# A change to a kernel

A Trainium2 kernel in Tile for eight cores. Each change is traced through the code before it is run; then its result is given, and at the end why.

## The inputs

From the reference program:

~~~python
kernel_name = 'mk_adj_preln_d1_adj_256_38f256'
_drawn_inputs = setup_float32
def setup_float32(seed: int = 0):
    np.random.seed(seed)
    _w = jnp.asarray
    def _rec_inputs():
        import jax
        import jax.numpy as jnp
        _gk = jax.random.key(0)
        x = -0.0005207 + 1.001 * jax.random.normal(jax.random.fold_in(_gk, 1), (8192, 256), jnp.float32)
        _w = (1.0 + jnp.arange(8192, dtype=jnp.float32)) ** -0.5
        _w = _w / _w.mean()
        _pij = jnp.clip(0.000488281 * _w[:, None] * _w[None, :], 0.0, 1.0)
        _a = jax.random.uniform(jax.random.fold_in(_gk, 2), (8192, 8192)) < _pij
        _a = jnp.logical_or(_a, jnp.eye(8192, dtype=bool))
        _af = _a.astype(jnp.float32)
        adj = _af
        return x, adj
    x, adj = _rec_inputs()
    def _L0_gnn_setup():
        import jax, jax.numpy as jnp
        import numpy as np
        N = 8192
        F = 256
        NEG_INF = -9000000000000000.0
        ALPHA = 0.2
        THRESH = 1e-06
        key = jax.random.key(0)
        k1, k2, k3, k4 = jax.random.split(key, 4)
        x = jax.random.normal(k1, (N, F), jnp.float32)
        h0 = jax.random.normal(k2, (N, F), jnp.float32)
        limit = float(np.sqrt(6.0 / (2 * F + 1)) * 1.414)
        a = jax.random.uniform(k3, (2 * F, 1), jnp.float32, -limit, limit)
        temp = jnp.zeros((5,), jnp.float32)
        adj = jax.random.bernoulli(k4, 0.005, (N, N)).astype(jnp.float32)
        adj = jnp.maximum(adj, jnp.eye(N, dtype=jnp.float32))
        return {'x': x, 'h0': h0, 'a': a, 'temp': temp, 'adj': adj, 'l': 1}
    _L0_gnn_all = _L0_gnn_setup()
    _L0_gnn_in = {k: v for k, v in _L0_gnn_all.items() if k in ('h0', 'a', 'temp', )}
    del _L0_gnn_all
    return {
        "x": x,
        "adj": adj,
        "L0_gnn_h0": _L0_gnn_in["h0"],
        "L0_gnn_a": _L0_gnn_in["a"],
        "L0_gnn_temp": _L0_gnn_in["temp"],
    }
def setup_float32(seed=0):
    import zlib
    import numpy as np
    out = dict(_drawn_inputs(seed))
    spreads = {'L0_gnn_temp': (0.0, 0.8)}
    factors = {}
    for name, (base, spread) in spreads.items():
        noise = np.random.default_rng([zlib.crc32(name.encode()), seed]).standard_normal(out[name].shape)
        drawn = base * np.exp(spread * noise) if base else spread * noise
        out[name] = jnp.asarray(drawn.astype(out[name].dtype))
    for name, factor in factors.items():
        out[name] = (out[name] * factor).astype(out[name].dtype)
    return out
def setup_inputs():
    return {k: jnp.asarray(v).astype(jnp.bfloat16) for k, v in setup_float32(0).items()}
~~~

## The kernel

This version passes the check below.

~~~python
from contextlib import ExitStack
import numpy as np
import ml_dtypes
from concourse import mybir
BF = mybir.dt.bfloat16
F32 = mybir.dt.float32
A = mybir.AluOpType
AF = mybir.ActivationFunctionType
NA = 3
THRESH = 1e-6
EPS = 1e-5
POOL_G = (1, 3)
def input_shard_spec():
    c8 = ("core_a", "core_b", "hbm")
    return {"adj": (c8, None), "x": (c8, None), "L0_gnn_h0": (c8, None)}
def kernel(tc, ins, outs):
    nc = tc.nc
    adj, x, h0 = ins["adj"], ins["x"], ins["L0_gnn_h0"]
    a_in, temp = ins["L0_gnn_a"], ins["L0_gnn_temp"]
    out = outs[0]
    groups = [list(range(8))]
    p = np.arange(128)
    ident_d = nc.inline_tensor(np.eye(128).astype(ml_dtypes.bfloat16), name="c_ident")
    jm = np.zeros((128, 132), np.float32)
    jm[:, :128] = (p[:, None] % 32 == p[None, :] % 32)
    jm[:, 128:] = (p[:, None] // 32 == np.arange(4)[None, :])
    jm_d = nc.inline_tensor(jm, name="c_jm")
    adjv = adj.rearrange("(qi pb ii par) (R q c) -> par pb q ii qi R c", qi=4, pb=4, ii=32, par=2, R=8, q=4)
    def rows(t):
        return t.rearrange("(q pb jj par) f -> q jj pb (par f)", q=4, pb=4, jj=32, par=2)
    xv, h0v = rows(x), rows(h0)
    outv = out.rearrange("(R q pb jj par) f -> par pb q jj R f", R=8, q=4, pb=4, jj=32, par=2)
    xs = ExitStack()
    with tc.sbuf_pool(name="p0", bufs=1) as p0, tc.sbuf_pool(name="pw", bufs=1) as pw, tc.sbuf_pool(name="pm", bufs=1) as pm:
        hm = p0.tile([128, 8, 257], BF, name="hm")
        featA = p0.tile([128, 8, NA, 256], BF, name="featA")
        sm = p0.tile([128, 64], F32, name="sm")
        coe, Ds, invD = sm[:, 0:5], sm[:, 8:16], sm[:, 16:24]
        c2p, hc1, k0, nc3, gam = (sm[:, i:i + 1] for i in range(24, 29))
        c1c = sm[:, 1:2]
        kap, fs = sm[:, 32:40], sm[:, 40:48]
        DT = p0.tile([128, 8, 2], F32, name="DT")
        D2 = p0.tile([128, 8, 8], BF, name="D2")
        ucol = p0.tile([128, 8, 4], F32, name="ucol")
        c32 = p0.tile([128, 2], F32, name="c32")
        s2sb = p0.tile([128, 128], F32, name="s2sb")
        zz = p0.tile([128, 8, 5], F32, name="zz")
        Wt = [pw.tile([128, 32, 128, 2], BF, name=f"W{b}", offset=b * 16384) for b in range(8)]
        hoff = 7 * 16384
        O_ST, O_MX, O_H = 0, 12288, 20480 + 1024
        O_R = O_H + 32896
        O_SQ = O_R + 4096
        def ht(shape, dt, name, off):
            return pw.tile(shape, dt, name=name, offset=hoff + off)
        h_all = pm.tile([128, 8, 8, 257], BF, name="h_all", offset=O_H)
        r_row = pm.tile([128, 8, 256], BF, name="r_row", offset=O_R)
        rr = r_row[:].rearrange("p R c -> p (R c)")
        with tc.psum_pool(name="acc", bufs=2) as accp, tc.psum_pool(name="s2p", bufs=2) as s2p:
            with tc.collective(replica_groups=groups, shared_outs=[r_row[:], h_all[:], featA[:]], sems=4) as c1:
                xt = ht([128, 4, 2, 256], BF, "xt", 0)
                for q in range(4):
                    eng = nc.sync if q % 2 == 0 else nc.scalar
                    eng.dma_start(out=xt[32 * q:32 * q + 32].rearrange("p pb par f -> p pb (par f)"), in_=xv[q])
                ident = ht([128, 128], BF, "ident", 12288)
                nc.gpsimd.dma_start(ident[:], ident_d[:])
                jt = ht([128, 132], F32, "jt", 12288 + 256)
                nc.gpsimd.dma_start(jt[:], jm_d[:])
                a_sb = ht([128, 4], BF, "a_sb", 13120)
                nc.gpsimd.dma_start(a_sb[:], a_in.rearrange("(w p) o -> p (w o)", w=4, p=128))
                tb = ht([128, 5], BF, "tb", 13152)
                nc.gpsimd.dma_start(tb[:], temp[:].partition_broadcast(128))
                nc.vector.memset(c32[:, 0:1], 1.0 / 32)
                nc.vector.memset(c32[:, 1:2], EPS)
                h = ht([128, 8, 256], BF, "h", 4096)
                stats = ht([128, 8, 6], F32, "stats", 13184)
                mv = ht([128, 8, 2], F32, "mv", 13376)
                rstd = ht([128, 8], F32, "rstd", 13440)
                nmr = ht([128, 8], F32, "nmr", 13472)
                for k in range(8):
                    nc.vector.bn_stats(stats[:, k], xt[:, k % 4, k // 4])
                    nc.vector.bn_aggr(mv[:, k], stats[:, k])
                nc.scalar.activation(rstd[:], mv[:, :, 1], AF.Ln, bias=c32[:, 1:2])
                nc.scalar.activation(rstd[:], rstd[:], AF.Exp, scale=-0.5)
                nc.vector.scalar_tensor_tensor(nmr[:], mv[:, :, 0], -1.0, rstd[:], A.mult, A.mult)
                for k in range(8):
                    if k >= 4:
                        nc.scalar.activation(h[:, k], xt[:, k % 4, k // 4], AF.Relu, scale=rstd[:, k:k + 1], bias=nmr[:, k:k + 1])
                    else:
                        nc.vector.tensor_scalar(h[:, k], xt[:, k % 4, k // 4], mv[:, k, 0:1], rstd[:, k:k + 1], A.subtract, A.mult)
                nc.vector.tensor_scalar(h[:, 0:4], h[:, 0:4], 0.0, None, A.max)
                hT = ht([128, 2, 8, 128], BF, "hT", 8192)
                with tc.psum_pool(name="hps", bufs=1) as hps:
                    for fc in range(2):
                        tp = hps.tile([128, 8, 128], BF, name=f"tp{fc}")
                        for k in range(8):
                            nc.tensor.transpose(tp[:, k], h[:, k, fc * 128:(fc + 1) * 128], ident[:])
                        if fc == 0:
                            nc.vector.tensor_copy(hT[:, fc], tp[:])
                        else:
                            nc.scalar.copy(hT[:, fc], tp[:])
                    rps = hps.tile([128, 256], F32, name="rps")
                    fu = hps.tile([128, 48], F32, name="fu")
                    hTq = hT[:].rearrange("f c (par pb) (q jj) -> f c q pb jj par", par=2, q=4)
                    for q in range(4):
                        for fc in range(2):
                            nc.tensor.matmul(
                                rps[32 * q:32 * q + 32, :],
                                a_sb[:, 2 + fc:3 + fc].broadcast_to([128, 32]),
                                hTq[:, fc, q],
                                start=(fc == 0), stop=(fc == 1),
                            )
                    rmine = ht([128, 256], BF, "rmine", 13504)
                    nc.scalar.activation(rmine[:], rps[:], AF.Exp, scale=0.8)
                    c1.remote_dma_broadcast_einops(r_row[:], rmine[:], remote_sem=c1.sems[0], repeat="R p c -> S p R c")
                    c1.wait_inc(c1.sems[0], 16, acquire=[r_row[:]])
                    fps = fu[:, 0:16].rearrange("p (k w) -> p k w", w=2)
                    for k in range(8):
                        for fc in range(2):
                            nc.tensor.matmul(fps[:, k], hT[:, fc, k], a_sb[:, fc::2], start=(fc == 0), stop=(fc == 1))
                    fsb = ht([128, 8, 2], F32, "fsb", 14016)
                    nc.vector.tensor_copy(fsb[:], fps)
                    mk = ht([128, 8, 4], F32, "mk", 14080)
                    nc.vector.tensor_tensor(
                        mk[:], fsb[:, :, 0:1].broadcast_to([128, 8, 4]),
                        jt[:, 128:132].unsqueeze(1).broadcast_to([128, 8, 4]), A.mult,
                    )
                    ups = fu[:, 16:48]
                    nc.tensor.matmul(ups, jt[:, 0:128], mk[:].rearrange("p a b -> p (a b)"), start=True, stop=True)
                    nc.scalar.activation(ucol[:].rearrange("p a b -> p (a b)"), ups, AF.Exp, scale=-0.8)
                    D = Ds
                    nc.scalar.activation(D, fsb[:, :, 1], AF.Exp, scale=0.2)
                    nc.vector.tensor_copy(hm[:, :, 256], D)
                    for k in range(8):
                        nc.scalar.activation(hm[:, k, 0:256], h[:, k], AF.Copy, scale=D[:, k:k + 1])
                    for hh in range(2):
                        c1.remote_dma_broadcast_einops(
                            h_all[:, :, 4 * hh:4 * hh + 4], hm[:, 4 * hh:4 * hh + 4],
                            remote_sem=c1.sems[1 + hh], repeat="R p k f -> S p R k f",
                        )
                        c1.wait_inc(c1.sems[1 + hh], 16, acquire=[h_all[:, :, 4 * hh:4 * hh + 4]])
                    nc.scalar.activation(invD, fsb[:, :, 1], AF.Exp, scale=-0.2)
                    nc.scalar.activation(coe, tb[:], AF.Exp, scale=-1.0)
                    nc.vector.tensor_scalar(coe, coe, 1.0, None, A.add)
                    nc.vector.reciprocal(coe, coe)
                    c0c, c2c, c3c = sm[:, 0:1], sm[:, 2:3], sm[:, 3:4]
                    nc.vector.tensor_scalar(c2p, c2c, -1.0, 1.0, A.mult, A.add)
                    nc.vector.tensor_scalar(hc1, c1c, 0.5, None, A.mult)
                    nc.vector.tensor_scalar(nc3, c3c, -1.0, None, A.mult)
                    omc1 = sm[:, 29:30]
                    nc.vector.tensor_scalar(omc1, c1c, -1.0, 1.0, A.mult, A.add)
                    nc.vector.tensor_tensor(k0, omc1, c0c, A.mult)
                    nc.vector.tensor_tensor(gam, omc1, k0, A.subtract)
                    nc.vector.tensor_scalar(DT[:, :, 0], D, THRESH, None, A.mult)
                    nc.vector.tensor_scalar(DT[:, :, 1], D, -THRESH, None, A.mult)
                for hh in range(2):
                    nc.scalar.activation(D2[:, :, 4 * hh:4 * hh + 4], h_all[:, :, 4 * hh:4 * hh + 4, 256], AF.Square)
                ph2p = xs.enter_context(tc.psum_pool(name="ph2", bufs=1))
                for b in range(8):
                    par_i, pb_i = b // 4, b % 4
                    W = Wt[b]
                    Wf = W[:].rearrange("p k i t -> p k (i t)").bitcast(F32)
                    halves = ((0, 1024), (1024, 2048)) if b == 0 else ((0, 2048),)
                    sts = []
                    for g in range(4):
                        n = 4 * b + g
                        st = pm.tile([128, 2048], BF, name=f"st{n % 3}", offset=O_ST + 4096 * (n % 3))
                        for q in range(4):
                            nc.sync.dma_start(out=st[32 * q:32 * q + 32].rearrange("p (R c) -> p R c", R=8), in_=adjv[par_i, pb_i, q][:, g])
                        mx = pm.tile([128, 2048], BF, name=f"mx{n % 2}", offset=O_MX + 4096 * (n % 2))
                        eng = nc.gpsimd if g in POOL_G else nc.vector
                        for lo, hi in halves:
                            nc.vector.tensor_scalar(mx[:, lo:hi], rr[:, lo:hi], ucol[:, b, g:g + 1], None, A.max)
                            eng.tensor_tensor(st[:, lo:hi], st[:, lo:hi], mx[:, lo:hi], A.mult)
                            nc.vector.transpose(
                                Wf[:, lo // 64:hi // 64, 32 * g:32 * g + 32],
                                st[:, lo:hi].bitcast(F32).rearrange("p (k j) -> p k j", j=32),
                            )
                    acc = accp.tile([128, 257], F32, name="acc")
                    n = 0
                    for R in range(8):
                        for par in range(2):
                            for pb in range(4):
                                nc.tensor.matmul(
                                    acc[:], W[:, 4 * R + pb, :, par], h_all[:, R, 4 * par + pb, :],
                                    start=(n == 0), stop=(n == 63),
                                )
                                n += 1
                    s2 = s2p.tile([128, 132], F32, name="s2")
                    nr = 1 if b == 6 else 4
                    for r0 in range(0, 8, nr):
                        i = (r0 // nr) % 2
                        if b == 6:
                            sq = pm.tile([128, 4 * nr, 128, 2], BF, name=f"sqs{i}", offset=O_SQ + 2048 * i)
                        elif b == 7:
                            sq = pm.tile([128, 4 * nr, 128, 2], BF, name=f"sqe{i}", offset=8192 * i)
                        else:
                            sq = ht([128, 4 * nr, 128, 2], BF, f"sq{i}", 8192 * i)
                        nc.scalar.activation(sq[:], W[:, 4 * r0:4 * r0 + 4 * nr], AF.Square)
                        for R in range(r0, r0 + nr):
                            for par in range(2):
                                for pb in range(4):
                                    nc.tensor.matmul(
                                        s2[32 * pb:32 * pb + 32, 0:128],
                                        D2[:, R, 4 * par + pb:4 * par + pb + 1].broadcast_to([128, 32]),
                                        sq[:, 4 * (R - r0) + pb, :, par],
                                        start=(R == 0 and par == 0), stop=(R == 7 and par == 1),
                                    )
                    nc.scalar.copy(s2sb[:], s2[:, 0:128])
                    nc.tensor.matmul(s2[:, 128:129], s2sb[:], c32[:, 0:1], start=True, stop=True, skip_group_check=True)
                    zr, S2n, cD, tm, zD = (zz[:, b, i:i + 1] for i in range(5))
                    nc.vector.reciprocal(zr, acc[:, 256:257])
                    nc.vector.tensor_scalar(S2n, s2[:, 128:129], zr, zr, A.mult, A.mult)
                    nc.gpsimd.tensor_scalar(cD, S2n, -0.5, c2p, A.mult, A.add)
                    nc.gpsimd.tensor_tensor(zD, zr, Ds[:, b:b + 1], A.mult)
                    ft = acc[:, 0:256]
                    hb = hm[:, b, 0:256]
                    nc.scalar.activation(hb, hb, AF.Copy, scale=cD)
                    nc.vector.scalar_tensor_tensor(ft, acc[:, 0:256], zD, hb, A.mult, A.add)
                    nc.vector.tensor_scalar(hb, ft, DT[:, b, 0:1], DT[:, b, 1:2], A.min, A.max)
                    nc.vector.tensor_tensor(hb, ft, hb, A.subtract)
                    nc.gpsimd.tensor_scalar(tm, S2n, hc1, k0, A.mult, A.add)
                    nc.gpsimd.tensor_tensor(kap[:, b:b + 1], tm, invD[:, b:b + 1], A.mult)
                    nc.gpsimd.tensor_scalar(tm, tm, nc3, c1c, A.mult, A.add)
                    nc.gpsimd.tensor_tensor(fs[:, b:b + 1], tm, zr, A.mult)
                    if b == NA - 1:
                        c1.remote_dma_broadcast_einops(featA[:], hm[:, 0:NA, 0:256], remote_sem=c1.sems[3], repeat="R p k f -> S p R k f")
                        c1.wait_inc(c1.sems[3], 16, acquire=[featA[:]])
            NB = 8 - NA
            featB = pm.tile([128, 8, NB, 256], BF, name="featB", offset=0)
            with tc.collective(replica_groups=groups, shared_outs=[featB[:]], sems=1) as c2:
                c2.remote_dma_broadcast_einops(featB[:], hm[:, NA:8, 0:256], remote_sem=c2.sems[0], repeat="R p k f -> S p R k f")
                c2.wait_inc(c2.sems[0], 16, acquire=[featB[:]])
            og = [pm.tile([128, 8, 256], BF, name=f"og{b}", offset=O_H + 4096 * b) for b in range(8)]
            base = pm.tile([128, 4, 2, 256], BF, name="base", offset=O_R)
            h0t = pm.tile([128, 4, 2, 256], BF, name="h0t", offset=O_SQ)
            for q in range(4):
                nc.sync.dma_start(out=base[32 * q:32 * q + 32].rearrange("p pb par f -> p pb (par f)"), in_=xv[q])
                nc.sync.dma_start(out=h0t[32 * q:32 * q + 32].rearrange("p pb par f -> p pb (par f)"), in_=h0v[q])
            for b in range(8):
                tmp = pm.tile([128, 256], F32, name="tmp", offset=20480)
                nc.vector.scalar_tensor_tensor(tmp[:], hm[:, b, 0:256], kap[:, b:b + 1], base[:, b % 4, b // 4], A.mult, A.add)
                nc.vector.scalar_tensor_tensor(base[:, b % 4, b // 4], h0t[:, b % 4, b // 4], gam, tmp[:], A.mult, A.add)
            ph2 = [ph2p.tile([128, 2, 256], F32, name=f"ph{i}") for i in range(4)]
            with tc.collective(replica_groups=groups, shared_outs=[o[:] for o in og], sems=8) as c3:
                for b in range(8):
                    for R in range(8):
                        for k in range(NA):
                            nc.tensor.matmul(
                                ph2[b // 2][:, b % 2], Wt[b][:, 4 * R + k % 4, :, k // 4], featA[:, R, k],
                                start=(R == 0 and k == 0 and b % 2 == 0), stop=False, skip_group_check=True,
                            )
                for b in range(8):
                    for R in range(8):
                        for k in range(NB):
                            kk = NA + k
                            nc.tensor.matmul(
                                ph2[b // 2][:, b % 2], Wt[b][:, 4 * R + kk % 4, :, kk // 4], featB[:, R, k],
                                start=False, stop=(R == 7 and k == NB - 1), skip_group_check=True,
                            )
                    nc.vector.scalar_tensor_tensor(base[:, b % 4, b // 4], ph2[b // 2][:, b % 2], fs[:, b:b + 1], base[:, b % 4, b // 4], A.mult, A.add)
                    c3.remote_dma_broadcast_einops(og[b][:], base[:, b % 4, b // 4], remote_sem=c3.sems[b], repeat="R p f -> S p R f")
                    c3.wait_inc(c3.sems[b], 16, acquire=[og[b][:]])
                    for q in range(4):
                        eng = (nc.sync, nc.scalar)[q % 2]
                        eng.dma_start(out=outv[b // 4, b % 4, q], in_=og[b][32 * q:32 * q + 32])
            xs.close()
~~~

## The check

Each version is built for the chip and then run in the instruction-level simulator with its race detector on. The run must end, and the outputs must be finite and agree with the reference within bounds. A version can fail by a data race, a semaphore race, a deadlock, NaN or inf, wrong values, a read of memory that it has not written, or a refusal by the build. The simulator fills memory that was never written with NaN and refuses most reads of bytes that still belong to an earlier tile. Tile gives a tile its slot at its first write; tiles of one tag take their slots in the order in which the code first writes them, while other ready work may be reordered; a deadlock over slots is found when the kernel is built. The race detector takes semaphore waits and drains, with what follows from them, as order. Queue order serves between TensorE's matmuls and transposes, except in the row-tile case below; on another engine it does not order a compute instruction's write after an earlier compute instruction's read, whatever the distance. It also counts as data races, when nothing orders them, two engines on one PSUM bank and 32-partition quadrant, reads included; two matmuls from different row tiles of one tiling mode into one bank and quadrant; and two Pool instructions in which different Q7 cores both read or both write the same 16 partitions, the cores being counted from each operand's start partition. A wait on an engine's compute instruction covers its earlier compute instructions. Most reads of SBUF or PSUM bytes last written under another tensor's name are refused, padding included.

## Change 1, to the kernel above

~~~diff
--- before.py
+++ after.py
@@ -32,7 +32,7 @@
     outv = out.rearrange("(R q pb jj par) f -> par pb q jj R f", R=8, q=4, pb=4, jj=32, par=2)
     xs = ExitStack()
     with tc.sbuf_pool(name="p0", bufs=1) as p0, tc.sbuf_pool(name="pw", bufs=1) as pw, tc.sbuf_pool(name="pm", bufs=1) as pm:
-        hm = p0.tile([128, 8, 257], BF, name="hm")
+        hm = p0.tile([128, 8, 258], BF, name="hm")
         featA = p0.tile([128, 8, NA, 256], BF, name="featA")
         sm = p0.tile([128, 64], F32, name="sm")
         coe, Ds, invD = sm[:, 0:5], sm[:, 8:16], sm[:, 16:24]
@@ -46,17 +46,17 @@
         s2sb = p0.tile([128, 128], F32, name="s2sb")
         zz = p0.tile([128, 8, 5], F32, name="zz")
         Wt = [pw.tile([128, 32, 128, 2], BF, name=f"W{b}", offset=b * 16384) for b in range(8)]
-        hoff = 7 * 16384
+        hoff = 6 * 16384
         O_ST, O_MX, O_H = 0, 12288, 20480 + 1024
-        O_R = O_H + 32896
+        O_R = O_H + 33024
         O_SQ = O_R + 4096
         def ht(shape, dt, name, off):
             return pw.tile(shape, dt, name=name, offset=hoff + off)
-        h_all = pm.tile([128, 8, 8, 257], BF, name="h_all", offset=O_H)
+        h_all = pm.tile([128, 8, 8, 258], BF, name="h_all", offset=O_H)
         r_row = pm.tile([128, 8, 256], BF, name="r_row", offset=O_R)
         rr = r_row[:].rearrange("p R c -> p (R c)")
         with tc.psum_pool(name="acc", bufs=2) as accp, tc.psum_pool(name="s2p", bufs=2) as s2p:
-            with tc.collective(replica_groups=groups, shared_outs=[r_row[:], h_all[:], featA[:]], sems=4) as c1:
+            with tc.collective(replica_groups=groups, shared_outs=[r_row[:], h_all[:], featA[:]], sems=6) as c1:
                 xt = ht([128, 4, 2, 256], BF, "xt", 0)
                 for q in range(4):
                     eng = nc.sync if q % 2 == 0 else nc.scalar
@@ -76,28 +76,33 @@
                 mv = ht([128, 8, 2], F32, "mv", 13376)
                 rstd = ht([128, 8], F32, "rstd", 13440)
                 nmr = ht([128, 8], F32, "nmr", 13472)
-                for k in range(8):
-                    nc.vector.bn_stats(stats[:, k], xt[:, k % 4, k // 4])
-                    nc.vector.bn_aggr(mv[:, k], stats[:, k])
-                nc.scalar.activation(rstd[:], mv[:, :, 1], AF.Ln, bias=c32[:, 1:2])
-                nc.scalar.activation(rstd[:], rstd[:], AF.Exp, scale=-0.5)
-                nc.vector.scalar_tensor_tensor(nmr[:], mv[:, :, 0], -1.0, rstd[:], A.mult, A.mult)
-                for k in range(8):
-                    if k >= 4:
-                        nc.scalar.activation(h[:, k], xt[:, k % 4, k // 4], AF.Relu, scale=rstd[:, k:k + 1], bias=nmr[:, k:k + 1])
-                    else:
-                        nc.vector.tensor_scalar(h[:, k], xt[:, k % 4, k // 4], mv[:, k, 0:1], rstd[:, k:k + 1], A.subtract, A.mult)
-                nc.vector.tensor_scalar(h[:, 0:4], h[:, 0:4], 0.0, None, A.max)
+                for hh in range(2):
+                    ks = slice(4 * hh, 4 * hh + 4)
+                    for k in range(4 * hh, 4 * hh + 4):
+                        nc.vector.bn_stats(stats[:, k], xt[:, k % 4, k // 4])
+                        nc.vector.bn_aggr(mv[:, k], stats[:, k])
+                    nc.scalar.activation(rstd[:, ks], mv[:, ks, 1], AF.Ln, bias=c32[:, 1:2])
+                    nc.scalar.activation(rstd[:, ks], rstd[:, ks], AF.Exp, scale=-0.5)
+                    nc.vector.scalar_tensor_tensor(nmr[:, ks], mv[:, ks, 0], -1.0, rstd[:, ks], A.mult, A.mult)
+                    for k in range(4 * hh, 4 * hh + 4):
+                        if hh == 0 or k == 7:
+                            nc.scalar.activation(h[:, k], xt[:, k % 4, k // 4], AF.Relu, scale=rstd[:, k:k + 1], bias=nmr[:, k:k + 1])
+                        else:
+                            nc.vector.tensor_scalar(h[:, k], xt[:, k % 4, k // 4], mv[:, k, 0:1], rstd[:, k:k + 1], A.subtract, A.mult)
+                            nc.vector.tensor_scalar(h[:, k], h[:, k], 0.0, None, A.max)
                 hT = ht([128, 2, 8, 128], BF, "hT", 8192)
                 with tc.psum_pool(name="hps", bufs=1) as hps:
-                    for fc in range(2):
-                        tp = hps.tile([128, 8, 128], BF, name=f"tp{fc}")
-                        for k in range(8):
-                            nc.tensor.transpose(tp[:, k], h[:, k, fc * 128:(fc + 1) * 128], ident[:])
-                        if fc == 0:
-                            nc.vector.tensor_copy(hT[:, fc], tp[:])
-                        else:
-                            nc.scalar.copy(hT[:, fc], tp[:])
+                    tps = [hps.tile([128, 8, 128], BF, name=f"tp{fc}") for fc in range(2)]
+                    for hh in range(2):
+                        for fc in range(2):
+                            tp = tps[hh]
+                            for k in range(4):
+                                nc.tensor.transpose(tp[:, 4 * fc + k], h[:, 4 * hh + k, fc * 128:(fc + 1) * 128], ident[:])
+                            src = tp[:, 4 * fc:4 * fc + 4]
+                            if fc == 0:
+                                nc.vector.tensor_copy(hT[:, fc, 4 * hh:4 * hh + 4], src)
+                            else:
+                                nc.scalar.copy(hT[:, fc, 4 * hh:4 * hh + 4], src)
                     rps = hps.tile([128, 256], F32, name="rps")
                     fu = hps.tile([128, 48], F32, name="fu")
                     hTq = hT[:].rearrange("f c (par pb) (q jj) -> f c q pb jj par", par=2, q=4)
@@ -130,14 +135,17 @@
                     D = Ds
                     nc.scalar.activation(D, fsb[:, :, 1], AF.Exp, scale=0.2)
                     nc.vector.tensor_copy(hm[:, :, 256], D)
+                    f2q = ht([128, 8, 2], F32, "f2q", 14272)
+                    nc.gpsimd.tensor_tensor(f2q[:], fsb[:], fsb[:], A.mult)
+                    nc.gpsimd.tensor_tensor(hm[:, :, 257], f2q[:, :, 0], f2q[:, :, 1], A.max)
                     for k in range(8):
-                        nc.scalar.activation(hm[:, k, 0:256], h[:, k], AF.Copy, scale=D[:, k:k + 1])
-                    for hh in range(2):
+                        nc.vector.tensor_scalar(hm[:, k, 0:256], h[:, k], D[:, k:k + 1], None, A.mult)
+                    for hh in range(4):
                         c1.remote_dma_broadcast_einops(
-                            h_all[:, :, 4 * hh:4 * hh + 4], hm[:, 4 * hh:4 * hh + 4],
+                            h_all[:, :, 2 * hh:2 * hh + 2], hm[:, 2 * hh:2 * hh + 2],
                             remote_sem=c1.sems[1 + hh], repeat="R p k f -> S p R k f",
                         )
-                        c1.wait_inc(c1.sems[1 + hh], 16, acquire=[h_all[:, :, 4 * hh:4 * hh + 4]])
+                        c1.wait_inc(c1.sems[1 + hh], 16, acquire=[h_all[:, :, 2 * hh:2 * hh + 2]])
                     nc.scalar.activation(invD, fsb[:, :, 1], AF.Exp, scale=-0.2)
                     nc.scalar.activation(coe, tb[:], AF.Exp, scale=-1.0)
                     nc.vector.tensor_scalar(coe, coe, 1.0, None, A.add)
@@ -152,8 +160,7 @@
                     nc.vector.tensor_tensor(gam, omc1, k0, A.subtract)
                     nc.vector.tensor_scalar(DT[:, :, 0], D, THRESH, None, A.mult)
                     nc.vector.tensor_scalar(DT[:, :, 1], D, -THRESH, None, A.mult)
-                for hh in range(2):
-                    nc.scalar.activation(D2[:, :, 4 * hh:4 * hh + 4], h_all[:, :, 4 * hh:4 * hh + 4, 256], AF.Square)
+                nc.scalar.activation(D2[:], h_all[:, :, :, 256], AF.Square)
                 ph2p = xs.enter_context(tc.psum_pool(name="ph2", bufs=1))
                 for b in range(8):
                     par_i, pb_i = b // 4, b % 4
@@ -163,10 +170,14 @@
                     sts = []
                     for g in range(4):
                         n = 4 * b + g
-                        st = pm.tile([128, 2048], BF, name=f"st{n % 3}", offset=O_ST + 4096 * (n % 3))
+                        if b < 6 and n % 7 < 4:
+                            st = pw.tile([128, 2048], BF, name=f"sw{n % 7}", offset=7 * 16384 + 4096 * (n % 7))
+                        else:
+                            i = n % 7 - 4 if b < 6 else n % 3
+                            st = pm.tile([128, 2048], BF, name=f"st{i}", offset=O_ST + 4096 * i)
                         for q in range(4):
                             nc.sync.dma_start(out=st[32 * q:32 * q + 32].rearrange("p (R c) -> p R c", R=8), in_=adjv[par_i, pb_i, q][:, g])
-                        mx = pm.tile([128, 2048], BF, name=f"mx{n % 2}", offset=O_MX + 4096 * (n % 2))
+                        mx = pm.tile([128, 2048], BF, name=f"mx{g in POOL_G}", offset=O_MX + 4096 * (g in POOL_G))
                         eng = nc.gpsimd if g in POOL_G else nc.vector
                         for lo, hi in halves:
                             nc.vector.tensor_scalar(mx[:, lo:hi], rr[:, lo:hi], ucol[:, b, g:g + 1], None, A.max)
@@ -177,11 +188,11 @@
                             )
                     acc = accp.tile([128, 257], F32, name="acc")
                     n = 0
-                    for R in range(8):
-                        for par in range(2):
+                    for par in range(2):
+                        for R in range(8):
                             for pb in range(4):
                                 nc.tensor.matmul(
-                                    acc[:], W[:, 4 * R + pb, :, par], h_all[:, R, 4 * par + pb, :],
+                                    acc[:], W[:, 4 * R + pb, :, par], h_all[:, R, 4 * par + pb, 0:257],
                                     start=(n == 0), stop=(n == 63),
                                 )
                                 n += 1
@@ -193,6 +204,8 @@
                             sq = pm.tile([128, 4 * nr, 128, 2], BF, name=f"sqs{i}", offset=O_SQ + 2048 * i)
                         elif b == 7:
                             sq = pm.tile([128, 4 * nr, 128, 2], BF, name=f"sqe{i}", offset=8192 * i)
+                        elif b == 5:
+                            sq = pw.tile([128, 4 * nr, 128, 2], BF, name=f"sq5{i}", offset=7 * 16384 + 8192 * i)
                         else:
                             sq = ht([128, 4 * nr, 128, 2], BF, f"sq{i}", 8192 * i)
                         nc.scalar.activation(sq[:], W[:, 4 * r0:4 * r0 + 4 * nr], AF.Square)
@@ -223,8 +236,8 @@
                     nc.gpsimd.tensor_scalar(tm, tm, nc3, c1c, A.mult, A.add)
                     nc.gpsimd.tensor_tensor(fs[:, b:b + 1], tm, zr, A.mult)
                     if b == NA - 1:
-                        c1.remote_dma_broadcast_einops(featA[:], hm[:, 0:NA, 0:256], remote_sem=c1.sems[3], repeat="R p k f -> S p R k f")
-                        c1.wait_inc(c1.sems[3], 16, acquire=[featA[:]])
+                        c1.remote_dma_broadcast_einops(featA[:], hm[:, 0:NA, 0:256], remote_sem=c1.sems[5], repeat="R p k f -> S p R k f")
+                        c1.wait_inc(c1.sems[5], 16, acquire=[featA[:]])
             NB = 8 - NA
             featB = pm.tile([128, 8, NB, 256], BF, name="featB", offset=0)
             with tc.collective(replica_groups=groups, shared_outs=[featB[:]], sems=1) as c2:
~~~

### Trace

1. The diff, hunk by hunk.
 - `hm` goes from 257 to 258 columns.
 - `hoff` moves scratch from the bytes of W7 to those of W6. `O_R` becomes `O_H + 33024`, `h_all` gets 258 columns, and c1 gets 6 semaphores.
 - LayerNorm statistics run in two halves over k. ReLU work is redivided between ScalarE and VectorE.
 - Transposes are grouped by `hh`: `tps[hh]` holds both fc halves in one bank.
 - New `f2q` (scratch at 14272) and column 257 of `hm` on Pool. The scaling of `hm` moves to VectorE, and the broadcast of `hm` becomes four pieces on sems 1..4.
 - `D2` becomes one activation.
 - Seven `st` buffers for b < 6: sw0..3 in W7's bytes, st0..2 in pm. `mx` is named by engine.
 - The acc loop puts par outside R and reads columns 0:257.
 - b == 5 squares into sq50/sq51 in W7's bytes.
 - featA uses sems[5].

2. Bytes. `h_all` is 8·8·258·2 = 33024, which agrees with `O_R = O_H + 33024`. O_H is 21504, so O_R is 54528 and O_SQ is 58624. The furthest pm end is O_SQ + 4096 = 62720. pw is 8·16384 = 131072. p0, padded to 32 bytes: hm 4128, featA 12288, sm 256, DT 64, D2 128, ucol 128, c32 32, s2sb 512, zz 160, together 17696. The total is 211488 against about 208 KiB, so about 1,300 bytes remain. The eight `og` tiles end at 21504 + 32768 = 54272, below O_R. It fits.

3. Scratch inside W6. Does `f2q` hit a neighbour? rmine covers 13504..14016, fsb 14016..14080, mk 14080..14208, f2q 14272..14336. No overlap, and all lie under 16384.

4. LayerNorm halves. For hh = 0, k runs 0..3 and `rstd[:, 0:4]`, `nmr[:, 0:4]` are written before the four Relu activations read them. For hh = 1, k = 4, 5, 6 use subtract, mult and then max with 0 on VectorE, and k = 7 uses Relu. Each `h[:, k]` is written once as max(0, (x−mean)·rstd). Removing the block-wide `max` over k 0..3 loses nothing, since those blocks now take Relu. Values hold.

5. Transposes and banks. Slot `4 * fc + k` of `tps[hh]` holds `h[:, 4hh+k]`, half fc, and is copied to `hT[:, fc, 4hh:4hh+4]`. First trip: hh=0, fc=0, slots 0..3 go to hT[:, 0, 0:4]. Last: hh=1, fc=1, slots 4..7 go to hT[:, 1, 4:8]. The mapping is right. A bank is 2 KiB and a tp tile is 8·128·2 = 2048, one bank.
 Does TensorE write slots 4..7 while VectorE reads slots 0..3 of the same bank? The Trainium skill's PSUM page makes that a collision even at different addresses. In Tile, any two engines on one bank of one tensor are serialized. The copy for fc=0 is traced before the fc=1 transposes, so these wait for VectorE; ScalarE's copy then waits for the transposes. That chain also separates the VectorE and ScalarE reads. A transpose's cleared written-bits leave data alone, and nothing accumulates there. PSUM still totals 2+2+4 banks.

6. New column 257. `f2q` = fsb² is written by Pool, then `hm[:, :, 257]` takes the max of its two columns. All operands are SBUF, which Pool may touch, and start at partition 0, so core k stays on its own 16 partitions. Is 257 unwritten when sent? The traced order puts it before the broadcasts, which read the whole `[128, 2, 258]` piece, and Tile adds the wait. Nothing reads column 257 afterwards: acc takes `0:257`, D2 takes 256. So its values cannot alter results.

7. Four pieces. hh = 0..3 sends k 2hh..2hh+1 on sems[1..4], each waited at 16 with an acquire of just that piece. sems[0] serves r_row, sems[5] featA: six distinct indices, each used once, so no wait can be met by another's increment. The other broadcasts, of k-counts 3 and 5 and of single rows, also wait for 16, so the count does not follow the shape. D2 reads `h_all[:, :, :, 256]` as [128, 8, 8], matching D2, and depends on all four pieces. Later in-place writes of `hb` follow the send's read as tracked accesses.

8. acc order. n counts 0..63 over par, R, pb; start at (0,0,0), stop at (1,7,3). Every (4R+pb, par) pairs with h_all index 4par+pb as before. Only the summation order changes.

9. Stage buffers. n=0..3 take sw0..3; n=4..6 take st0..2; n=7 takes sw0 again. n=18,19,20 take st0,1,2; n=21,22,23 take sw0,1,2. From b=6, n=24 → st0, n=25 → st1, and n=31 → st1. The same name always has the same offset and shape, and the four q transfers fill all 128 partitions of 2048 columns, so no stale byte is read. `mxFalse` sits at 12288 and `mxTrue` at 16384, ending at 20480 where `tmp` begins. Each `mx` has one buffer, and its rewrite waits for the previous multiply.

10. Overlays in W7. sw3 is last filled at n=17, sw2 at n=23. sq50 covers sw0 and sw1, sq51 covers sw2 and sw3. The squares read W5, which is complete only after the transposes of n=20..23, and those read the last sw tiles. So sw tiles need no slot after sq5 begins. W7's first write is at n=28, in b=7.

11. Could a W tile take its bytes before the scratch that precedes it, and so deadlock? W6 lasts into the final matmuls. sq of b=4 needs W6's bytes; W6's first write is at n=24, with the whole b=5 build between. When sq0 of b=3 is released, sq0 of b=4 is the earlier ready work and takes it while sq1 of b=3 may still stand, so W6 cannot have all 16384 bytes at once. sq5 against W7 likewise has the whole b=6 build between, and sq5 does not wait for sq of b=4. b=6 squares in O_SQ, outside both W6 and W7. b=7 squares over st and mx, last used by n=31 before W7 is complete. This is an ordering by scheduler priority, not a dependency, and it is the thinnest place; the printed lines show no cycle.

12. Start-up tiles against sq0 and sq1 of b=0: those squares overlay xt, h, hT, rmine, fsb, all traced earlier, and full writes precede reads. W7's bytes now hold no start-up tile, so sw0 can load at once.

13. Weighing. No fault was found. The riskiest new access is the shared transpose bank, closed by `src = tp[:, 4 * fc:4 * fc + 4]` being traced before the next four transposes, under Tile's bank tracking; next come the slot order of W6 and W7, separated by one full build each. The forecast is a pass, with a small chance of a slot deadlock.

Verdict before the run: it passes the check (chance of passing: 83 in 100).

### Result

The version was refused by the build.

~~~text
AssertionError: tensor_tensor on nc.gpsimd: max with in0 dt.float32, in1 dt.float32 and out dt.bfloat16 has no Pool-engine datapath: with a floating-point out the Pool engine runs only pow, or add, subtract and mult on floating-point inputs (neuron-cc: NCC_IBIR766 "the Pool engine only supports pow/add/subtract/mult for float TensorTensor", or NCC_IXCG966 / NCC_IXCG083 when in0 is a 32- or 64-bit integer); use nc.vector.tensor_tensor
~~~

## Trying a fix

The build refuses a Pool `tensor_tensor` whose operation is `max`, with both inputs float32 and a bfloat16 output: with a floating-point output, Pool runs only pow, add, subtract and mult. The line is `nc.gpsimd.tensor_tensor(hm[:, :, 257], f2q[:, :, 0], f2q[:, :, 1], A.max)`, added by the change; `f2q` is F32 and `hm` is BF. Step 6 checked its memory, partitions and order, but not whether Pool has the operation. The same slip occurs nowhere else in print: the `f2q` square and the three other `nc.gpsimd.tensor_tensor` lines are mult, and the other `A.max` instructions run on `nc.vector`. A repair that keeps the maximum has to give it to an engine that computes it and leave column 257 written before the four sends. VectorE does both with the same operands, while the square can stay on Pool.

~~~diff
--- before.py
+++ after.py
@@ -138,5 +138,5 @@
                     f2q = ht([128, 8, 2], F32, "f2q", 14272)
                     nc.gpsimd.tensor_tensor(f2q[:], fsb[:], fsb[:], A.mult)
-                    nc.gpsimd.tensor_tensor(hm[:, :, 257], f2q[:, :, 0], f2q[:, :, 1], A.max)
+                    nc.vector.tensor_tensor(hm[:, :, 257], f2q[:, :, 0], f2q[:, :, 1], A.max)
                     for k in range(8):
                         nc.vector.tensor_scalar(hm[:, k, 0:256], h[:, k], D[:, k:k + 1], None, A.mult)
~~~

VectorE takes the float maximum, and Tile makes it wait for Pool's square and makes the sends wait for it. Both inputs start at partition 0, so no quadrant differs. No tile, byte or semaphore is added. The refusal came while the code was being traced, so later lines are untested: the overlays in the bytes of W6 and W7 could still hide a fault. Their first writes follow program order, each after the last earlier use, which favours a pass. Chance of passing: 86 in 100.

The patched version passed the check.

The run confirms that `max` on Pool was the only obstacle: once it runs on VectorE, the version passes; the patched version was not run on a chip. The patch cures the fault. Column 257 still gets its maximum, the square stays on Pool, and the change is otherwise intact. It gives up only having Pool compute that maximum and adds no order beyond the data dependences. No other printed line needs mending.

## Why change 1 failed

The deciding rule is which operators Pool has when the output is floating-point, and it comes from the message. Before the change every Pool `tensor_tensor` multiplied, as in `nc.gpsimd.tensor_tensor(zD, zr, Ds[:, b:b + 1], A.mult)` and, through `eng`, in the product of `st` and `mx`. That operator kept those lines legal, and it does the same for the new square.

On a chip. The build refuses this version, so no program exists and nothing reaches a chip.

The trace in hindsight. Step 6 went wrong. It met the very line, "`hm[:, :, 257]` takes the max of its two columns", and tested the operands' memory, start partition and Q7 cores, but never the operator against the engine and the dtypes. The printed code gave a warning: before the change every Pool `tensor_tensor` uses `A.mult`, and every `A.max` runs on `nc.vector`. That contrast marks the operator as new to the engine, though the float rule itself is stated only by the message. Step 13 then ranked the transpose bank as the riskiest access and named no Pool operator.

Step 11 is wrong to call the order of the overlays one of scheduler priority. For overlapping tiles placed by offset, Tile keeps the first writes in program order, each waiting for the last use of the tiles written earlier on its bytes. So neither W6 nor W7 can take its bytes before the squares that precede it, and the patched version, which keeps these overlays, builds.

The reason in step 10 fits sw0 to sw2 alone: sw3 is last filled at n=17, which is read into W4 and not by the transposes of n=20..23. The same rule makes sq51 wait for it. Step 4 says that each `h[:, k]` is written once, but for k = 4, 5 and 6 it is written twice, first normalized and then clamped in place; the values it gives are right.

To carry over. When a change adds an elementwise instruction on `nc.gpsimd`, check its operator together with the input and output dtypes, besides memory and partitions: a floating-point `tensor_tensor` with `A.max` is refused there, while `A.mult` is accepted.
